# A change to a kernel

A Trainium2 kernel in raw Bass. Each change is traced through the code before it is run; then its result is given, and at the end why.

## The inputs

From the reference program:

~~~python
kernel_name = 'mk_hybrid_d1_jaxref_r4_208a9e'
~~~

The reference program's inputs, by name, type and shape:

~~~text
L0_attn_a_x: float32 [4, 2048, 256]
L0_attn_a_w_qkv: float32 [256, 768]
L0_attn_a_w_proj: float32 [256, 256]
L0_attn_a_b_proj: float32 [256]
L0_attn_b_Wq: float32 [256, 256]
L0_attn_b_Wk: float32 [256, 256]
L0_attn_b_Wv: float32 [256, 256]
L0_attn_b_Wo: float32 [256, 256]
L0_ffn_CB: float32 [256, 256]
L0_ffn_SCB: float32 [256]
L0_ffn_bias: float32 [256]
~~~

## The kernel

This version passes the check below. Parts that the changes do not touch are left out, as marked.

~~~python
from contextlib import ExitStack, contextmanager
import numpy as np
import concourse.bass as bass
from concourse import mybir
F32 = mybir.dt.float32
BF16 = mybir.dt.bfloat16
F32R = mybir.dt.float32r
ALU = mybir.AluOpType
ACT = mybir.ActivationFunctionType
AX = mybir.AxisListType.X
P = 128
B, S, C = 4, 2048, 256
H, D = 16, 16
HG = 4
NG = H // HG
STEPS = B * NG
KC = C // P
QG = 4
GW = S // QG
TG = GW // P
NT = S // P
WIN = 32
WQ = 64
NW = S // WQ
PAD = WIN
SP_ = S + 2 * PAD
X_RING = 8
A_RING = 4
M_RING = 3
RING = 4
PARTS = 3
ROWS = 6 * D
TOPS = 3 * HG
TOP_ROWS = slice(6 * D, 6 * D + 3 * HG)
VW = D + 1
# ... lines 36 to 42 stand in the diff
ROW_LOADS = len(Q_BLOCKS) + len(K_BLOCKS)
UPPER, LOWER = 0, 1
TERMS = [(UPPER, UPPER), (UPPER, LOWER), (LOWER, UPPER)]
PRODUCTS = [(k, *x) for k in range(KC) for x in TERMS]
def constants():
    f = np.float32
    ident = np.eye(P, dtype=f)
    k, q = np.arange(P)[:, None], np.arange(P)[None, :]
    causal_kq = np.where(k > q, NEG, 0.0).astype(f)
    causal_q = np.zeros((P, GW), f)
    causal_q[:, GW - P:] = causal_kq.T
    kk = np.arange(P + 2 * WIN)[None, :]
# ... lines 55 to 62 stand in the diff
    first, last = mid & (k >= WIN), mid & (k < P - WIN)
    n = GW // WQ
    win_k = np.stack([np.concatenate([first] + [mid] * (n - 1), 1), np.concatenate([mid] * n, 1),
                      np.concatenate([mid] * (n - 1) + [last], 1)], 1)
    win_k = np.where(win_k, 0.0, NEG).astype(f)
    own_top = np.zeros((PARTS, HG, HG, S // 2), np.uint32)
    for j in range(HG):
        own_top[:, j, j] = 0x3F803F80
    idx = np.arange(S, dtype=f)
    scale = (f(1.0) / (np.power(f(10000.0), np.arange(0, D, 2, dtype=f) / f(D)) + np.finfo(f).eps)).astype(f)
# ... lines 73 to 84 stand in the diff
    def sb(self, name, shape, dt=F32):
        return self.ctx.enter_context(self.nc.sbuf_tensor(f"{self.tag}_{name}", shape, dt))
    def ps(self, name, shape):
        return self.ctx.enter_context(self.nc.psum_tensor(f"{self.tag}_{name}", shape, F32))
    def sem(self, name):
        s = self.ctx.enter_context(self.nc.semaphore(f"{self.tag}_{name}", num=self.first_sem + len(self.sems)))
        self.sems.append(s)
        return s
    def barrier_and_clear(self):
        nc = self.nc
        first = self.first_sem
        nc.multi_engine_barrier([nc.tensor.engine, nc.vector.engine, nc.scalar.engine, nc.gpsimd.engine,
                                 nc.sync.engine], sems_to_clear=range(first, first + len(self.sems)))
def setup_phase(nc, dram, con, w):
    with ExitStack() as ctx:
        m = Memory(nc, ctx, w["first_sem"], "setup")
        loaded = [m.sem(f"loaded{i}") for i in range(3)]
        cb_scaled, cb_turned, upper_done, done = (m.sem(n) for n in ("cb_scaled", "cb_turned", "upper_done", "done"))
# ... lines 103 to 108 stand in the diff
        turned = m.ps("turned", [P, KC, C])
        def rows(x):
            return x.rearrange("(k p) n -> p k n", p=P)
        def for_all(x):
# ... lines 113 to 123 stand in the diff
                for i, group in enumerate(loads):
                    for dst, src in group:
                        sp.dma_start(dst, src, allow_slow_non_contiguous=True).then_inc(loaded[i], 16)
                for i, group in enumerate(loads):
                    sp.wait_ge(loaded[i], 16 * len(group))
            @block.vector
            def _(dve):
                dve.wait_ge(loaded[1], 16 * len(loads[1]))
                for k in range(KC):
# ... lines 133 to 136 left out
                for i, (name, x, _) in enumerate(splits):
                    dve.wait_ge(upper_done, i + 1)
                    dve.tensor_tensor(w[name][:, LOWER], x[:], w[name][:, UPPER], ALU.subtract).then_inc(done, 1)
                dve.wait_ge(bias_upper, 1)
                dve.tensor_tensor(halves[:, LOWER], full_bias[:], halves[:, UPPER], ALU.subtract).then_inc(bias_lower, 1)
# ... lines 142 to 147 left out
                for i, name in enumerate(("b_proj", "b_ffn")):
                    dve.tensor_tensor(w[name][0:2], picked[:, UPPER, i], picked[:, LOWER, i], ALU.add).then_inc(done, 1)
            @block.scalar
            def _(act):
                for name, x, i in splits:
# ... lines 153 to 156 left out
                    act.activation(w[name][:, UPPER], x[:], ACT.Copy).then_inc(upper_done, 1)
                act.wait_ge(loaded[2], 16 * len(loads[2]))
                act.activation(halves[:, UPPER], full_bias[:], ACT.Copy).then_inc(bias_upper, 1)
# ... lines 160 to 166 left out
            def _(pe):
                pe.wait_ge(loaded[0], 16 * len(loads[0]))
                pe.wait_ge(cb_scaled, KC)
                for k in range(KC):
                    for n in range(KC):
                        last = pe.transpose(turned[:, k, n * P:(n + 1) * P], cb[:, n, k * P:(k + 1) * P], w["ident"][:])
                last.then_inc(cb_turned, 1)
# ... lines 174 to 182 stand in the diff
    kinds = [k for k in "fq" if f"stat_{k}" in lag]
    last_add = "ffn" if has_ffn else "project"
    with ExitStack() as ctx:
        m = Memory(nc, ctx, w["first_sem"], tag)
        X = m.sb("X", [P, X_RING, TG, C])
        power = m.sb("power", [P, TG])
        stats = m.sb("stats", [P, TG, 6])
        mv, var, minus, rstd, shift, xn, xT = {}, {}, {}, {}, {}, {}, {}
# ... lines 191 to 199 left out
        if w_proj is not None:
            y_bank = [m.ps(f"y_bank{k}", [P, 2, C]) for k in range(2)]
        x_in = [m.sem(f"x_in{i}") for i in range(X_RING)]
        x_out = [m.sem(f"x_out{i}") for i in range(X_RING)]
        power_set, ones_set, zeros_set, stats_done = (m.sem(n) for n in ("power_set", "ones_set", "zeros_set", "stats_done"))
        mv_done, var_done, minus_done, rstd_done, shift_done, xn_done, turned, upper_done, halves_done = (
            {k: m.sem(f"{n}_{k}") for k in kinds}
            for n in ("mv_done", "var_done", "minus_done", "rstd_done", "shift_done", "xn_done", "turned", "upper_done", "halves_done"))
        y_done, y_added = m.sem("y_done"), m.sem("y_added")
# ... lines 209 to 214 stand in the diff
            sums_in, inverted, inv_out, scaled = (m.sem(n) for n in ("sums_in", "inverted", "inv_out", "scaled"))
        if w_qkv is not None:
            R = m.sb("R", [P, RING, GW])
            parts = m.sb("parts", [P, RING, PARTS, GW], BF16)
            v_rows = m.sb("v_rows", [P, RING, 2, H, VW])
            QKB = 2 if w_proj is not None else 4
            qk_bank = [m.ps(f"qk_bank{k}", [P, GW]) for k in range(QKB)]
            v_bank = [m.ps(f"v_bank{k}", [P, 2, C]) for k in range(2)]
            qk_done, hi_done, rest_done, mid_done, low_done = (
                m.sem(n) for n in ("qk_done", "hi_done", "rest_done", "mid_done", "low_done"))
            parts_out = [m.sem(f"parts_out{i}") for i in range(RING)]
# ... lines 226 to 235 stand in the diff
        LAST_HEADS = slice((STEPS - 1) * HG, STEPS * HG)
        def last_heads(x):
            return x[LAST_HEADS, :].rearrange("h (x c) -> (h x) c", c=HG * S // P)
        def slots(stages):
            for t in range(NGR + max(lag.values())):
                for stage in stages:
                    if stage in lag and 0 <= t - lag[stage] < NGR:
                        yield stage, t - lag[stage]
        y_uses = [x for x in slots(["project", "ffn"])]
        y_place = {x: 2 * n for n, x in enumerate(y_uses)}
        t_uses = [x for x in slots(["turn_f", "turn_q"])]
        t_place = {x: n for n, x in enumerate(t_uses)}
        with nc.Block() as block:
            @block.sync
            def _(sp):
# ... lines 251 to 253 left out
                def load_inv(g):
                    for k in range(KC):
                        src = attn["inv"].rearrange("(b k h) s -> b k h s", b=B, k=KC)[
                            g // QG, k, :, g % QG * GW:(g % QG + 1) * GW]
                        sp.dma_start(inv[:, g % A_RING, k, :], src.unsqueeze(1).broadcast_to([H // KC, D, GW])
                                     ).then_inc(inv_in[g % A_RING], 16)
                def load_at(g):
                    cols = slice(g % QG * GW, (g % QG + 1) * GW)
                    sp.dma_start(at[:, g % A_RING], attn["out"].rearrange("(b k h) d s -> b (h d) k s", b=B, k=KC)[
                        g // QG, :, :, cols]).then_inc(at_in[g % A_RING], 16)
                def load_x(g):
                    sp.dma_start(X[:, g % X_RING], tokens(src, g)).then_inc(x_in[g % X_RING], 16)
                for g in range(X_RING):
                    if w_proj is not None and g < A_RING:
                        load_at(g)
                        load_inv(g)
# ... lines 270 to 279 stand in the diff
                if windows:
                    sp.wait_ge(zeros_set, 1)
                    for first in (0, PAD + S):
                        sp.dma_start(scr["v"][first:first + PAD], zeros[:]).then_inc(pads_out, 16)
                n_qk = n_v = 0
                for t in range(NGR + max(lag.values()) + 2):
                    g = t - 1
                    if w_proj is not None and 0 <= g < NGR - A_RING:
                        sp.wait_ge(scaled, g + 1)
                        if g + A_RING == (B - 1) * QG:
# ... lines 290 to 296 stand in the diff
                        if 0 <= g < NGR:
                            sp.wait_ge(y_added, y_place[last_add, g] + 2)
                            sp.dma_start(tokens(dst, g), X[:, g % X_RING]).then_inc(x_out[g % X_RING], 16)
                        g -= 1
                    else:
                        g = t - 1 - lag["norm_q"]
                    if 0 <= g < NGR - X_RING:
                        if w_qkv is not None:
# ... lines 305 to 309 left out
                    if 0 <= g < NGR:
                        for i in range(4):
                            sp.wait_ge(low_done, n_qk + 1)
                            sp.wait_ge(mid_done, n_qk + 1)
                            sp.wait_ge(hi_done, n_qk + 1)
                            sp.dma_start(
                                scr["qk"][i // 2][g // QG * 2 + i % 2, :, :, :,
                                                  g % QG * GW:(g % QG + 1) * GW].rearrange("h d p s -> (h d) p s"),
                                parts[:, n_qk % RING]).then_inc(parts_out[n_qk % RING], 16)
# ... lines 319 to 322 left out
                            first = PAD + (g % QG) * GW + i // 2 * 2 * P
                            sp.dma_start(v_of[first:first + 2 * P, g // QG].rearrange("(u p) c -> p u c", p=P),
                                         v_rows[:, n_v % RING].rearrange("p u h c -> p u (h c)")
                                         ).then_inc(v_out[n_v % RING], 16)
# ... lines 327 to 330 left out
                if n_qk:
                    for i in range(RING):
                        sp.wait_ge(parts_out[i], 16 * (n_qk // RING))
                        sp.wait_ge(v_out[i], 16 * (n_v // RING))
# ... lines 335 to 337 left out
            def _(dve):
                n_stat = n_qk = 0
                dve.memset(power[:], -0.5).then_inc(power_set, 1)
                if windows:
                    dve.memset(zeros[:], 0.0).then_inc(zeros_set, 1)
                if w_proj is not None:
                    dve.wait_ge(sums_in, 16)
# ... lines 345 to 351 stand in the diff
                            dve.wait_ge(x_in[g % X_RING], 16 * (g // X_RING + 1))
                        for i in range(2):
                            n = y_place[stage, g] + i
# ... lines 355 to 360 stand in the diff
                            dve.wait_ge(x_in[g % X_RING], 16 * (g // X_RING + 1))
                        else:
                            dve.wait_ge(y_added, y_place[{"f": "project", "q": "ffn"}[k], g] + 2)
                        for i in range(TG):
# ... lines 365 to 373 left out
                    if stage in ("turn_f", "turn_q"):
                        k = stage[-1]
                        for c in range(KC):
                            dve.wait_ge(upper_done[k], KC * g + c + 1)
# ... lines 378 to 399 stand in the diff
                        pool.wait_ge(at_in[g % A_RING], 16 * (g // A_RING + 1))
                        pool.wait_ge(inv_in[g % A_RING], 16 * KC * (g // A_RING + 1))
                        pool.tensor_tensor(at[:, g % A_RING], at[:, g % A_RING], inv[:, g % A_RING],
                                           ALU.mult).then_inc(scaled, 1)
                    if stage in ("rstd_f", "rstd_q"):
                        k = stage[-1]
# ... lines 406 to 408 left out
                        pool.tensor_scalar(var[k][:], mv[k][:, g % 2, :, 1], EPS, None, ALU.add).then_inc(var_done[k], 1)
# ... lines 410 to 420 left out
                    if stage in ("qkv_0", "qkv_1"):
                        for i in range(2):
                            pool.wait_ge(rest_done, n_qk + 1)
                            pool.wait_ge(mid_done, n_qk + 1)
                            if n_qk >= RING:
                                pool.wait_ge(parts_out[n_qk % RING], 16 * (n_qk // RING))
                            pool.tensor_tensor(parts[:, n_qk % RING, 2, :], R[:, n_qk % RING, :], parts[:, n_qk % RING, 1, :],
                                               ALU.subtract).then_inc(low_done, 1)
                            n_qk += 1
# ... lines 430 to 441 stand in the diff
                        act.wait_ge(shift_done[k], g + 1)
                        if g >= 2:
                            act.wait_ge(turned[k], KC * (g - 1))
                        for i in range(TG):
                            act.activation(xn[k][:, g % 2, i, :], X[:, g % X_RING, i, :], ACT.Identity,
                                           bias=shift[k][:, g % 2, i:i + 1], scale=rstd[k][:, g % 2, i:i + 1]
                                           ).then_inc(xn_done[k], 1)
                    if stage in ("turn_f", "turn_q"):
                        k = stage[-1]
                        for c in range(KC):
                            act.wait_ge(turned[k], KC * g + c + 1)
                            if g >= 2:
                                if k == "f":
                                    act.wait_ge(y_done, y_place["ffn", g - 2] + 2)
                                else:
                                    act.wait_ge(qk_done, 4 * (g - 1))
                                    act.wait_ge(v_done, TG // 2 * (g - 1))
# ... lines 459 to 468 stand in the diff
                        def values():
                            nonlocal n_v
                            act.wait_ge(v_done, n_v + 1)
                            if not n_v:
                                act.wait_ge(ones_set, 1)
                            if n_v >= RING:
                                act.wait_ge(v_out[n_v % RING], 16 * (n_v // RING))
                            act.activation(v_rows[:, n_v % RING, :, :, 0:D],
                                           v_bank[n_v % 2][:].rearrange("p u (h d) -> p u h d", h=H),
                                           ACT.Copy).then_inc(v_copied, 1)
                            n_v += 1
                        hi(n_qk)
                        if stage == "qkv_1" and joined:
                            mid(n_qk - 1)
                        hi(n_qk + 1)
                        mid(n_qk)
                        values()
                        if stage == "qkv_1" or not joined:
                            mid(n_qk + 1)
                        n_qk += 2
# ... lines 489 to 501 stand in the diff
                        for i in range(2):
                            n = y_place[stage, g] + i
                            if n >= 2:
                                pe.wait_ge(y_added, n - 1)
                            for x in range(2):
                                bank = y_bank[n % 2][:, x, :]
# ... lines 508 to 521 stand in the diff
                        pe.wait_ge(xn_done[k], TG * (g + 1))
                        n = t_place[stage, g]
                        if n:
                            before, gb = t_uses[n - 1]
                            pe.wait_ge(halves_done[before[-1]], KC * (gb + 1))
                        for c in range(KC):
                            for i in range(TG):
                                last = pe.transpose(t_bank[c][:, i * P:(i + 1) * P],
                                                    xn[k][:, g % 2, i, c * P:(c + 1) * P], w["ident"][:])
                            last.then_inc(turned[k], 1)
                    if stage in ("qkv_0", "qkv_1"):
# ... lines 533 to 545 stand in the diff
                            if i % 2:
                                if n_v >= 2:
                                    pe.wait_ge(v_copied, n_v - 1)
                                for x in range(2):
                                    rows = slice((i // 2 * 2 + x) * P, (i // 2 * 2 + x + 1) * P)
                                    for p, (c, x_half, w_half) in enumerate(PRODUCTS):
                                        last = pe.matmul(v_bank[n_v % 2][:, x, :], xT["q"][:, g % 2, x_half, c, rows],
                                                         w[w_qkv][:, w_half, c, 2 * C:3 * C], start=(p == 0),
                                                         stop=(p == len(PRODUCTS) - 1))
                                last.then_inc(v_done, 1)
                                n_v += 1
        m.barrier_and_clear()
def attention_phase(nc, con, w, scr, tag, windows, score_scale):
    KW = P + 2 * WIN
    QT = NT
    if windows:
        units = [(g, None, None, 0) for g in range(QG)]
    else:
        units = []
        for g in range(QG):
            full, diag = list(range(TG * g)), list(range(TG * g, TG * (g + 1)))
# ... lines 567 to 589 left out
    with ExitStack() as ctx:
        m = Memory(nc, ctx, w["first_sem"], tag)
        QA = m.sb("QA", [P, BUFS, HG, SP_], BF16)
        KA = m.sb("KA", [P, BUFS, HG, SP_], BF16)
        VT = NW if windows else NT
        V_LOADS = VT // NT
        V_BUFS = 1 if windows else 2
        OUTS = HG + 1
# ... lines 598 to 604 stand in the diff
        top_parts = m.sb("top_parts", [P, 2, TG, PARTS, HG], BF16)
        low = m.sb("low", [P, LOWS, GW], BF16)
# ... lines 607 to 613 stand in the diff
            mask_q = m.sb("mask_q", [P, GW])
        junk = m.sb("junk", [P, 2, GW], BF16)
        step_sums = m.sb("step_sums", [P, 2, HG * S // P])
        s_bank = m.ps("s_bank", [P, 2, 2, GW])
        m_bank = [m.ps(f"m_bank{i}", [P, GW]) for i in range(M_RING)]
        o_bank = m.ps("o_bank", [P, GW])
        part_set, o_set, mask_set, mask_q_in, mask_k_in, pads_set, qk_first = (
            m.sem(n) for n in ("part_set", "o_set", "mask_set", "mask_q_in", "mask_k_in", "pads_set", "qk_first"))
        own_in = m.sem("own_in")
        sums_in, inverted, inv_out = m.sem("sums_in"), m.sem("inverted"), m.sem("inv_out")
        qk_in = [m.sem(f"qk_in{k}") for k in range(BUFS)]
        v_in = [m.sem(f"v_in{g}") for g in range(QG)]
        low_in = m.sem("low_in")
        out_done = [m.sem(f"out_done{i}") for i in range(2)]
        s_done, exp_done, pv_done = m.sem("s_done"), m.sem("exp_done"), m.sem("pv_done")
        m_done, m_free, top_done = m.sem("m_done"), m.sem("m_free"), m.sem("top_done")
        neg_done, split_1, split_2, split_3, split_4, top_turned, low_done = (
            m.sem(n) for n in ("neg_done", "split_1", "split_2", "split_3", "split_4", "top_turned", "low_done"))
        o_copied = m.sem("o_copied")
# ... lines 633 to 640 left out
        def load_v(sp, batch, g):
# ... lines 642 to 645 left out
            for i, first in enumerate((0, WQ) if windows else (PAD,)):
                dst = V[:, batch % V_BUFS, g * tiles + i:(g + 1) * tiles:V_LOADS]
                first += g * GW
                sp.dma_start(dst.rearrange("p u h c -> p u (h c)"),
                             src[first:first + GW].rearrange("(u p) c -> p u c", p=P)).then_inc(v_in[g], 16)
# ... lines 651 to 656 left out
        def slots():
            return [(n, (n - LEAD) // U, (n - LEAD) % U) for n in range(STEPS * U + LEAD + 2)]
# ... lines 659 to 689 left out
        def wait_bank(pe, *use):
            n = place[use] - M_RING
            if n >= 0:
                what = ring[n][1]
                pe.wait_ge({"job": m_free, "turn_top": low_done}[what], reads_before[n][what])
        with nc.Block() as block:
            @block.sync
            def _(sp):
# ... lines 698 to 703 left out
                sp.dma_start(mask_q[:].rearrange("p a n -> p (a n)") if windows else mask_q[:],
                             con["win_q" if windows else "causal_q"]).then_inc(mask_q_in, 16)
                load(sp, 0, 0, qk_in[0], (0,), first=EARLY)
                for buf in range(BUFS):
                    sp.dma_start(KA[TOP_ROWS, buf, :, PAD:PAD + S], con["own_top"].bitcast(BF16)).then_inc(own_in, 16)
# ... lines 709 to 713 left out
                for n, k, u in slots():
# ... lines 715 to 722 left out
                    for k, g in copied_in(n):
# ... lines 724 to 728 left out
                        if g % 2:
                            sp.wait_ge(o_copied, k * QG + g + 1)
                            cols = slice((g - 1) * GW, (g + 1) * GW)
                            half = g // 2
                            for j in range(HG):
                                sp.dma_start(scr["out"][k * HG + j, :, cols],
                                    o_sb[32 * j:32 * j + D, half, :]).then_inc(out_done[half], 16)
# ... lines 736 to 742 left out
            def _(pe):
                n_half = n_pv = 0
                def scores(k, u, half):
# ... lines 746 to 755 left out
                    for i in range(2):
                        j = 2 * half + i
                        bank = s_bank[:, n_half % 2, i, :]
                        if windows:
                            v = 0 if g == 0 else 2 if g == QG - 1 else 1
                            pe.matmul(bank, w["ident_b"][:], mask_k[:, v, :], start=True, stop=False)
                            for n in range(GW // WQ):
                                q0 = g * GW + n * WQ
                                last = pe.matmul(bank[:, n * WQ:(n + 1) * WQ], KA[0:ROWS + TOPS, buf, j, q0:q0 + P],
                                                 QA[0:ROWS + TOPS, buf, j, PAD + q0:PAD + q0 + WQ],
                                                 start=False, stop=(n == GW // WQ - 1))
                        else:
                            diag = kb >= TG * g
                            last = pe.matmul(bank[:, off:GW], KA[0:ROWS + TOPS, buf, j, PAD + kb * P:PAD + (kb + 1) * P],
                                             QA[0:ROWS + TOPS, buf, j, PAD + g * GW + off:PAD + (g + 1) * GW],
                                             start=True, stop=not diag)
                            if diag:
                                last = pe.matmul(bank[:, off:off + P], w["ident_b"][:], mask_k[:],
                                                 start=False, stop=True)
                    last.then_inc(s_done, 1)
                    n_half += 1
                def values(k, u):
# ... lines 778 to 780 left out
                    first = u == last_unit.get(g - 1, -1) + 1
# ... lines 782 to 786 left out
                    if first and k * QG + g:
                        pe.wait_ge(o_copied, k * QG + g)
                    if windows:
                        for n in range(GW // WQ):
                            for j in range(HG):
                                last = pe.matmul(o_bank[32 * j:32 * j + VW, n * WQ:(n + 1) * WQ],
                                                 V[:, buf, g * (GW // WQ) + n, k % NG * HG + j, :],
                                                 probs[:, n_pv % 2, j, n * WQ:(n + 1) * WQ], start=True, stop=True)
                    else:
                        for j in range(HG):
                            last = pe.matmul(o_bank[32 * j:32 * j + VW, off:GW], V[:, buf, kb, k % NG * HG + j, :],
                                             probs[:, n_pv % 2, j, off:GW], start=first, stop=(u == last_unit[g]))
                    last.then_inc(pv_done, 1)
                    n_pv += 1
                def maxima(k, i):
# ... lines 802 to 810 left out
                    bank = bank_of(k, "job", i)
                    q_tile = lambda t, j=j: QA[0:ROWS, buf, j, PAD + t * P:PAD + (t + 1) * P]
                    if windows:
                        for x in range(2):
                            last = pe.matmul(bank[:, x * KW:(x + 1) * KW], q_tile(t + x),
                                             KA[0:ROWS, buf, j, (t + x) * P:(t + x) * P + KW], start=True, stop=True)
                    else:
                        for h in range(heads):
                            last = pe.matmul(bank[:, h * n:(h + 1) * n], q_tile(t, j + h),
                                             KA[0:ROWS, buf, j + h, PAD + c * GW:PAD + c * GW + n], start=True, stop=True)
                    last.then_inc(m_done, 1)
                for k, what, x in order:
# ... lines 823 to 828 left out
                    else:
# ... lines 830 to 832 left out
                        for t in range(TG):
                            last = pe.matmul(bank_of(k, what, x)[TOP_ROWS, t * P:(t + 1) * P],
                                             top_parts[:, n % 2, t].rearrange("p r j -> p (r j)"), w["ident_b"][:],
                                             start=True, stop=True)
                        last.then_inc(top_turned, 1)
            @block.scalar
            def _(act):
                load(act, 0, 0, qk_first, (1,), end=EARLY)
                load(act, 0, 0, qk_in[0], (1,), first=EARLY)
                act.dma_start(mask_f, con["win_k" if windows else "causal_kq"]).then_inc(mask_k_in, 16)
                act.wait_ge(mask_k_in, 16)
                act.activation(mask_k[:].rearrange("p a n -> p (a n)") if windows else mask_k[:],
                               mask_f, ACT.Copy).then_inc(mask_set, 1)
                act.wait_ge(mask_set, 1)
                n_half = n_pv = 0
                for slot, k, u in slots():
# ... lines 849 to 859 left out
                    for k, g in copied_in(slot):
# ... lines 861 to 864 left out
                        act.activation(o_sb[:, n // 2 % 2, n % 2 * GW:(n % 2 + 1) * GW], o_bank[:],
                                       ACT.Copy).then_inc(o_copied, 1)
                    for k, g in turned_in(slot):
                        n = k * QG + g
                        act.wait_ge(top_turned, n + 1)
                        if n >= LOWS:
                            act.wait_ge(low_in, n - LOWS + 1)
                        act.activation(low[TOP_ROWS, n % LOWS, :], bank_of(k, "turn_top", g)[TOP_ROWS, :],
                                       ACT.Copy).then_inc(low_done, 1)
            @block.vector
            def _(dve):
                n_job = n_top = 0
                dve.memset(part[:], LOWEST).then_inc(part_set, 1)
# ... lines 878 to 885 left out
                for k in range(STEPS):
                    for u in range(U):
                        if u == INVERT_AT[1] and k >= INVERT_AT[0] + 1:
                            invert(k - INVERT_AT[0] - 1)
                        for i in jobs_at[u]:
                            g, j, t, c, n, heads = jobs[i]
# ... lines 892 to 904 stand in the diff
                                    dve.wait_ge(m_free, n_job - 1)
                                for h in range(heads):
                                    ins = dve.tensor_tensor_reduce(
                                        junk[:, n_job % 2, h * n:(h + 1) * n], bank[:, h * n:(h + 1) * n],
                                        mask_q[:, GW - n:GW], 1.0, LOWEST, ALU.add, ALU.max, part[:, j + h, t, c:c + 1])
                            else:
                                ins = dve.tensor_reduce(part[:, j, t, c:c + 1], bank[:, 0:n], AX, ALU.max)
# ... lines 912 to 923 left out
            def _(pool):
                for X in (QA, KA):
                    pool.memset(X[:, :, :, 0:PAD], 0.0).then_inc(pads_set, 1)
                    pool.memset(X[:, :, :, PAD + S:SP_], 0.0).then_inc(pads_set, 1)
                pool.wait_ge(pads_set, 4)
                def place(n):
                    pool.wait_ge(low_done, n + 1)
# ... lines 931 to 933 left out
                for n in range(QG * STEPS):
# ... lines 935 to 946 left out
                    pool.tensor_tensor(rest[:], neg[:], half[:, :, 0], ALU.subtract).then_inc(split_2, 1)
# ... lines 948 to 950 left out
                    pool.tensor_tensor(half[:, :, 2], rest[:], half[:, :, 1], ALU.subtract).then_inc(split_4, 1)
                    place(n)
        m.barrier_and_clear()
def program(nc, dram, con, out):
    with ExitStack() as ctx:
        def sb(name, shape, dt=F32):
            return ctx.enter_context(nc.sbuf_tensor(name, shape, dt))
# ... lines 958 to 964 stand in the diff
        qk = [nc.dram_tensor(n, (B * 2, H // 2, D, PARTS, S), BF16, kind="Internal").ap() for n in ("q_parts", "k_parts")]
        v = nc.dram_tensor("values", (SP_, B * H * VW), F32, kind="Internal").ap()
        attn = {"out": nc.dram_tensor("attn_out", (B * H, D, S), F32, kind="Internal").ap(),
                **{n: nc.dram_tensor(f"attn_{n}", (B * H, S), F32, kind="Internal").ap() for n in ("sums", "inv")}}
        def rows(x):
            return lambda b: x[b].rearrange("(t p) c -> p t c", p=P)
        setup_phase(nc, dram, con, w)
        token_phase(nc, dram, con, w, {"qk": qk, "v": v}, "first", rows(dram["x"]), None, None, None, None, False,
# ... lines 973 to 981 left out
def kernel(**inputs):
# ... lines 983 to 987 left out
    arrays, dram, con = {}, {}, {}
    for short, name in _INS.items():
        a = _np.ascontiguousarray(inputs[name])
        arrays[f"in_{short}"] = a
        dram[short] = nc.dram_tensor(f"in_{short}", a.shape, _mybir.dt.from_np(a.dtype), kind="ExternalInput").ap()
    for name, a in constants().items():
        arrays[f"const_{name}"] = a
        con[name] = nc.dram_tensor(f"const_{name}", a.shape, _mybir.dt.from_np(a.dtype), kind="ExternalInput").ap()
# ... lines 996 to 999 left out
~~~

## The check

Each version is built for the chip and then run in the instruction-level simulator with its race detector on. The run must end, and the outputs must be finite and agree with the reference within bounds. A version can fail by a data race, a semaphore race, a deadlock, NaN or inf, wrong values, a read of memory that it has not written, or a refusal by the build. The simulator fills memory that was never written with NaN and refuses most reads of bytes that still belong to an earlier tile.

## Change 1, to the kernel above

~~~diff
--- before.py
+++ after.py
@@ -36,7 +36,7 @@
 NEG = -1e30
 LOWEST = -3e38
 EPS = 1e-5
-LOWS = 4
+LOWS = 3
 BUFS = 3
 Q_BLOCKS = [0, 1, 0, 1, 2, 0]
 K_BLOCKS = [0, 0, 1, 1, 0, 2]
@@ -55,8 +55,7 @@
     qq = np.arange(P)[:, None]
     mid = (kk - qq >= 0) & (kk - qq <= 2 * WIN)
     first, last = mid & (kk >= WIN), mid & (kk < P + WIN)
-    win_q = np.stack([np.concatenate([first, mid], 1), np.concatenate([mid, mid], 1),
-                      np.concatenate([mid, last], 1)], 1)
+    win_q = np.stack([first, mid, last], 1)
     win_q = np.where(win_q, 0.0, NEG).astype(f)
     qq = np.arange(WQ)[None, :]
     mid = (k - qq >= 0) & (k - qq <= 2 * WIN)
@@ -73,12 +72,9 @@
     ang = (idx[:, None] * scale[None, :]).astype(f)
     pos = np.stack([np.sin(ang), np.cos(ang)], -1).reshape(S, D).astype(f)
     pos_d = np.ascontiguousarray(pos.T)
-    upper = (pos_d.view(np.uint32) & np.uint32(0xFFFFF000)).view(f)
-    pos_t = np.concatenate([upper, pos_d - upper], 0)
-    spread = np.tile(np.eye(D, dtype=f), (2, P // D))
     return {"ident": ident, "causal_kq": causal_kq, "causal_q": causal_q,
             "win_q": np.ascontiguousarray(win_q.reshape(P, -1)), "win_k": np.ascontiguousarray(win_k.reshape(P, -1)),
-            "pos_t": pos_t, "own_top": own_top.reshape(TOPS, HG, -1).view(f), "spread": np.ascontiguousarray(spread)}
+            "pos_d": pos_d, "own_top": own_top.reshape(TOPS, HG, -1).view(f)}
 class Memory:
     def __init__(self, nc, ctx, first_sem, tag):
         self.nc, self.ctx, self.first_sem, self.tag, self.sems = nc, ctx, first_sem, tag, []
@@ -103,6 +99,7 @@
         cb = m.sb("cb", [P, KC, C])
         scb = m.sb("scb", [P, KC])
         full = {n: m.sb(f"full_{n}", [P, KC, 3 * C]) for n in ("qkv_a", "qkv_b")}
+        full.update({n: m.sb(f"full_{n}", [P, KC, C]) for n in ("proj_a", "proj_b")})
         full_bias, halves, picked = m.sb("full_bias", [2, 2, C]), m.sb("halves", [2, 2, 2, C], F32R), m.sb("picked", [2, 2, 2, C])
         zeroed, bias_upper, bias_lower, bias_picked = (
             m.sem(n) for n in ("zeroed", "bias_upper", "bias_lower", "bias_picked"))
@@ -113,11 +110,12 @@
             return x.rearrange("(o n) -> o n", o=1).broadcast_to([2, C])
         loads = [[(full["qkv_a"][:], rows(dram["w_qkv"])), (w["ident"][:], con["ident"])],
                  [(cb[:], rows(dram["CB"])), (scb[:], dram["SCB"].rearrange("(k p) -> p k", p=P))],
-                 [(w["proj_a"][:], rows(dram["w_proj"])),
+                 [(full["proj_a"][:], rows(dram["w_proj"])),
                   (full["qkv_b"][:, :, 0:C], rows(dram["Wq"])), (full["qkv_b"][:, :, C:2 * C], rows(dram["Wk"])),
-                  (full["qkv_b"][:, :, 2 * C:3 * C], rows(dram["Wv"])), (w["proj_b"][:], rows(dram["Wo"])),
+                  (full["qkv_b"][:, :, 2 * C:3 * C], rows(dram["Wv"])), (full["proj_b"][:], rows(dram["Wo"])),
                   (full_bias[:, 0, :], for_all(dram["b_proj"])), (full_bias[:, 1, :], for_all(dram["b_ffn"]))]]
-        splits = [("qkv_a", full["qkv_a"], 0), ("ffn", turned, None), ("qkv_b", full["qkv_b"], 2)]
+        splits = [("qkv_a", full["qkv_a"], 0), ("ffn", turned, None), ("qkv_b", full["qkv_b"], 2),
+                  ("proj_a", full["proj_a"], 2), ("proj_b", full["proj_b"], 2)]
         with nc.Block() as block:
             @block.sync
             def _(sp):
@@ -174,9 +172,9 @@
         m.barrier_and_clear()
 def token_phase(nc, dram, con, w, scr, tag, src, dst, attn, w_proj, b_proj, has_ffn, w_qkv, pos, windows):
     lag = {(False, True): dict(stat_q=0, rstd_q=1, norm_q=1, turn_q=2, qkv_0=3, qkv_1=3),
-           (True, True): dict(scale_a=0, project=1, stat_f=1, rstd_f=1, norm_f=1, turn_f=2, ffn=3, stat_q=3, rstd_q=4,
-                              norm_q=4, turn_q=5, qkv_0=6, qkv_1=6),
-           (True, False): dict(scale_a=0, project=1, stat_f=1, rstd_f=1, norm_f=2, turn_f=3, ffn=4),
+           (True, True): dict(scale_a=0, split_a=1, project=2, stat_f=2, rstd_f=2, norm_f=2, turn_f=3, ffn=4, stat_q=4,
+                              rstd_q=5, norm_q=5, turn_q=6, qkv_0=7, qkv_1=7),
+           (True, False): dict(scale_a=0, split_a=1, project=2, stat_f=2, rstd_f=2, norm_f=3, turn_f=4, ffn=5),
            }[w_proj is not None, w_qkv is not None]
     NGR = B * QG
     joined = w_proj is not None
@@ -209,6 +207,8 @@
         if w_proj is not None:
             at = m.sb("at", [P, A_RING, KC, GW])
             inv = m.sb("inv", [P, A_RING, KC, GW])
+            at_parts = m.sb("at_parts", [P, 2, 2, KC, GW], F32R)
+            at_upper, at_lower = m.sem("at_upper"), m.sem("at_lower")
             inv_in = [m.sem(f"inv_in{i}") for i in range(A_RING)]
             at_in = [m.sem(f"at_in{i}") for i in range(A_RING)]
             last_sums = m.sb("last_sums", [P, 2, HG * S // P])
@@ -226,10 +226,8 @@
             v_done, v_copied = m.sem("v_done"), m.sem("v_copied")
             v_out = [m.sem(f"v_out{i}") for i in range(RING)]
             if pos:
-                pos_sb = m.sb("pos", [P, S], F32R)
-                spread = m.sb("spread", [P, P], F32R)
-                pos_zero, pos_in, pos_set = m.sem("pos_zero"), m.sem("pos_in"), m.sem("pos_set")
-                pos_full, spread_full = R[:].rearrange("p r n -> p (r n)"), m.sb("spread_full", [P, P])
+                pos_sb = m.sb("pos", [P, S])
+                pos_in, summed = m.sem("pos_in"), m.sem("summed")
             if windows:
                 zeros = m.sb("zeros", [PAD, B * H * VW])
                 pads_out = m.sem("pads_out")
@@ -270,10 +268,8 @@
                     load_x(g)
                     if g == 0 and w_proj is not None:
                         sp.dma_start(last_sums[:, 0], last_heads(attn["sums"])).then_inc(sums_in, 16)
-                    if g == 0 and pos:
-                        sp.wait_ge(pos_zero, 2)
-                        sp.dma_start(pos_full[0:2 * D], con["pos_t"]).then_inc(pos_in, 16)
-                        sp.dma_start(spread_full[0:2 * D], con["spread"]).then_inc(pos_in, 16)
+                    if g == 2 and pos:
+                        sp.dma_start(pos_sb[:], con["pos_d"].unsqueeze(0).broadcast_to([P // D, D, S])).then_inc(pos_in, 16)
                 if w_proj is not None:
                     sp.wait_ge(inverted, 1)
                     sp.dma_start(last_heads(attn["inv"]), last_sums[:, 1]).then_inc(inv_out, 16)
@@ -290,7 +286,7 @@
                             sp.wait_ge(inv_out, 16)
                         load_inv(g + A_RING)
                     if w_proj is not None and 0 <= g - 1 < NGR - A_RING:
-                        sp.wait_ge(y_done, y_place["project", g - 1] + 2)
+                        sp.wait_ge(at_lower, g)
                         load_at(g - 1 + A_RING)
                     if dst:
                         g = t - 1 - lag[last_add]
@@ -345,7 +341,7 @@
                     dve.reciprocal(last_sums[:, 1], last_sums[:, 0]).then_inc(inverted, 1)
                 if w_qkv is not None:
                     dve.memset(v_rows[:], 1.0).then_inc(ones_set, 1)
-                for stage, g in slots(["project", "stat_f", "turn_f", "ffn", "turn_q", "qkv_0", "qkv_1", "stat_q"] if w_proj is not None else
+                for stage, g in slots(["project", "stat_f", "split_a", "turn_f", "ffn", "turn_q", "qkv_0", "qkv_1", "stat_q"] if w_proj is not None else
                                       ["qkv_0", "turn_q", "qkv_1", "stat_q"]):
                     if stage in ("project", "ffn"):
                         if stage == "project":
@@ -355,6 +351,10 @@
                             dve.wait_ge(y_done, n + 1)
                             x = X[:, g % X_RING, 2 * i:2 * i + 2, :]
                             dve.tensor_tensor(x, y_bank[n % 2][:], x, ALU.add).then_inc(y_added, 1)
+                    if stage == "split_a":
+                        dve.wait_ge(at_upper, g + 1)
+                        dve.tensor_tensor(at_parts[:, g % 2, LOWER], at[:, g % A_RING], at_parts[:, g % 2, UPPER],
+                                          ALU.subtract).then_inc(at_lower, 1)
                     if stage in ("stat_f", "stat_q"):
                         k = stage[-1]
                         if w_proj is None:
@@ -378,22 +378,27 @@
                             dve.tensor_tensor(xT[k][:, g % 2, LOWER, c, :], t_bank[c][:], xT[k][:, g % 2, UPPER, c, :],
                                               ALU.subtract).then_inc(halves_done[k], 1)
                     if stage in ("qkv_0", "qkv_1"):
+                        if pos and not n_qk:
+                            dve.wait_ge(pos_in, 16)
+                        if pos:
+                            for n in (n_qk, n_qk + 1):
+                                dve.wait_ge(qk_done, n + 1)
+                                if n >= RING:
+                                    dve.wait_ge(mid_done, n - RING + 1)
+                                    dve.wait_ge(low_done, n - RING + 1)
+                                dve.tensor_tensor(R[:, n % RING, :], qk_bank[n % QKB][:],
+                                                  pos_sb[:, g % QG * GW:(g % QG + 1) * GW], ALU.add).then_inc(summed, 1)
                         for i in range(2):
                             dve.wait_ge(hi_done, n_qk + 1)
-                            if pos and not n_qk:
-                                dve.wait_ge(pos_set, 2)
-                            if n_qk >= RING:
+                            if n_qk >= RING and not pos:
                                 dve.wait_ge(mid_done, n_qk - RING + 1)
                                 dve.wait_ge(low_done, n_qk - RING + 1)
-                            dve.tensor_tensor(R[:, n_qk % RING, :], qk_bank[n_qk % QKB][:], parts[:, n_qk % RING, 0, :],
-                                              ALU.subtract).then_inc(rest_done, 1)
+                            dve.tensor_tensor(R[:, n_qk % RING, :], R[:, n_qk % RING, :] if pos else qk_bank[n_qk % QKB][:],
+                                              parts[:, n_qk % RING, 0, :], ALU.subtract).then_inc(rest_done, 1)
                             n_qk += 1
             @block.gpsimd
             def _(pool):
                 n_qk = 0
-                if pos:
-                    pool.memset(pos_full, 0.0).then_inc(pos_zero, 1)
-                    pool.memset(spread_full[:], 0.0).then_inc(pos_zero, 1)
                 pool.wait_ge(power_set, 1)
                 for stage, g in slots(["rstd_q", "scale_a", "rstd_f", "qkv_0", "qkv_1"]):
                     if stage == "scale_a":
@@ -430,12 +435,13 @@
             @block.scalar
             def _(act):
                 n_qk = n_v = 0
-                if pos:
-                    act.wait_ge(pos_in, 32)
-                    act.activation(pos_sb[:], pos_full, ACT.Copy).then_inc(pos_set, 1)
-                    act.activation(spread[:], spread_full[:], ACT.Copy).then_inc(pos_set, 1)
-                for stage, g in slots(["turn_f", "norm_q", "turn_q", "qkv_0", "qkv_1", "norm_f"] if w_proj is not None else
+                for stage, g in slots(["split_a", "turn_f", "norm_q", "turn_q", "qkv_0", "qkv_1", "norm_f"] if w_proj is not None else
                                       ["qkv_0", "turn_q", "qkv_1", "norm_q"]):
+                    if stage == "split_a":
+                        act.wait_ge(scaled, g + 1)
+                        if g >= 2:
+                            act.wait_ge(y_done, y_place["project", g - 2] + 2)
+                        act.activation(at_parts[:, g % 2, UPPER], at[:, g % A_RING], ACT.Copy).then_inc(at_upper, 1)
                     if stage in ("norm_f", "norm_q"):
                         k = stage[-1]
                         act.wait_ge(rstd_done[k], g + 1)
@@ -459,10 +465,11 @@
                             act.activation(xT[k][:, g % 2, UPPER, c, :], t_bank[c][:], ACT.Copy).then_inc(upper_done[k], 1)
                     if stage in ("qkv_0", "qkv_1"):
                         def hi(n):
-                            act.wait_ge(qk_done, n + 1)
+                            act.wait_ge(summed if pos else qk_done, n + 1)
                             if n >= RING:
                                 act.wait_ge(parts_out[n % RING], 16 * (n // RING))
-                            act.activation(parts[:, n % RING, 0, :], qk_bank[n % QKB][:], ACT.Copy).then_inc(hi_done, 1)
+                            act.activation(parts[:, n % RING, 0, :], R[:, n % RING, :] if pos else qk_bank[n % QKB][:],
+                                           ACT.Copy).then_inc(hi_done, 1)
                         def mid(n):
                             act.wait_ge(rest_done, n + 1)
                             act.activation(parts[:, n % RING, 1, :], R[:, n % RING, :], ACT.Copy).then_inc(mid_done, 1)
@@ -489,13 +496,11 @@
             @block.tensor
             def _(pe):
                 n_qk = n_v = 0
-                if pos:
-                    pe.wait_ge(pos_set, 2)
                 for stage, g in slots(["project", "turn_f", "ffn", "turn_q", "qkv_0", "qkv_1"] if w_proj is not None else
                                       ["qkv_0", "turn_q", "qkv_1"]):
                     if stage in ("project", "ffn"):
                         if stage == "project":
-                            pe.wait_ge(scaled, g + 1)
+                            pe.wait_ge(at_lower, g + 1)
                         else:
                             pe.wait_ge(halves_done["f"], KC * (g + 1))
                         bias = {"project": b_proj, "ffn": "b_ffn"}[stage]
@@ -508,14 +513,10 @@
                                 rows = slice((2 * i + x) * P, (2 * i + x + 1) * P)
                                 if bias:
                                     last = pe.matmul(bank, w["ones"][:], w[bias][:], start=True, stop=False)
-                                if stage == "project":
-                                    for c in range(KC):
-                                        last = pe.matmul(bank, at[:, g % A_RING, c, rows], w[w_proj][:, c, :],
-                                                         start=(c == 0 and not bias), stop=(c == KC - 1))
-                                else:
-                                    for p, (c, x_half, w_half) in enumerate(PRODUCTS):
-                                        last = pe.matmul(bank, xT["f"][:, g % 2, x_half, c, rows], w["ffn"][:, w_half, c, :],
-                                                         start=(p == 0 and not bias), stop=(p == len(PRODUCTS) - 1))
+                                left, right = (at_parts, w[w_proj]) if stage == "project" else (xT["f"], w["ffn"])
+                                for p, (c, x_half, w_half) in enumerate(PRODUCTS):
+                                    last = pe.matmul(bank, left[:, g % 2, x_half, c, rows], right[:, w_half, c, :],
+                                                     start=(p == 0 and not bias), stop=(p == len(PRODUCTS) - 1))
                             last.then_inc(y_done, 1)
                     if stage in ("turn_f", "turn_q"):
                         k = stage[-1]
@@ -533,13 +534,10 @@
                         pe.wait_ge(halves_done["q"], KC * (g + 1))
                         for i in (0, 1) if stage == "qkv_0" else (2, 3):
                             if n_qk >= QKB:
-                                pe.wait_ge(rest_done, n_qk - QKB + 1)
-                            if pos:
-                                pe.matmul(qk_bank[n_qk % QKB][:], spread[:], pos_sb[:, g % QG * GW:(g % QG + 1) * GW],
-                                          start=True, stop=False)
+                                pe.wait_ge(summed if pos else rest_done, n_qk - QKB + 1)
                             for p, (c, x_half, w_half) in enumerate(PRODUCTS):
                                 last = pe.matmul(qk_bank[n_qk % QKB][:], w[w_qkv][:, w_half, c, i * P:(i + 1) * P],
-                                                 xT["q"][:, g % 2, x_half, c, :], start=(p == 0 and not pos),
+                                                 xT["q"][:, g % 2, x_half, c, :], start=(p == 0),
                                                  stop=(p == len(PRODUCTS) - 1))
                             last.then_inc(qk_done, 1)
                             n_qk += 1
@@ -598,7 +596,7 @@
         V = m.sb("V", [P, V_BUFS, VT, H, VW])
         probs = m.sb("probs", [P, 2, HG, GW])
         o_sb = m.sb("o_sb", [P, 2, 2 * GW])
-        part = m.sb("part", [P, HG, QT, QG])
+        part = m.sb("part", [P, HG, QT, 1 if windows else QG])
         top = m.sb("top", [P, 2, HG, TG])
         neg = m.sb("neg", [P, TG, HG])
         rest = m.sb("rest", [P, TG, HG])
@@ -607,7 +605,7 @@
         if windows:
             mask_f = probs[:, 0, 0:3, :].rearrange("p a n -> p (a n)")
             mask_k = m.sb("mask_k", [P, 3, GW], BF16)
-            mask_q = m.sb("mask_q", [P, 3, 2 * KW])
+            mask_q = m.sb("mask_q", [P, 3, KW])
         else:
             mask_f = probs[:, 0, 0, 0:P]
             mask_k = m.sb("mask_k", [P, P], BF16)
@@ -892,13 +890,13 @@
                             bank = bank_of(k, "job", i)
                             dve.wait_ge(m_done, n_job + 1)
                             if windows:
-                                v = 0 if t == 0 else 2 if t == QT - 2 else 1
                                 if n_job >= 2:
                                     dve.wait_ge(m_free, n_job - 1)
                                 for x in range(2):
+                                    v = 0 if t + x == 0 else 2 if t + x == QT - 1 else 1
                                     ins = dve.tensor_tensor_reduce(
                                         junk[:, n_job % 2, x * KW:(x + 1) * KW], bank[:, x * KW:(x + 1) * KW],
-                                        mask_q[:, v, x * KW:(x + 1) * KW], 1.0, LOWEST, ALU.add, ALU.max,
+                                        mask_q[:, v, :], 1.0, LOWEST, ALU.add, ALU.max,
                                         part[:, j, t + x, 0:1])
                             elif c == t // TG:
                                 if n_job >= 2:
@@ -958,7 +956,7 @@
         with nc.semaphore("lowest_free") as lowest:
             first_sem = lowest.num
         w = {"first_sem": first_sem, **{n: sb(n, [P, 2, KC, 3 * C], F32R) for n in ("qkv_a", "qkv_b")},
-             "ffn": sb("ffn", [P, 2, KC, C], F32R), **{n: sb(n, [P, KC, C]) for n in ("proj_a", "proj_b")},
+             **{n: sb(n, [P, 2, KC, C], F32R) for n in ("ffn", "proj_a", "proj_b")},
              **{n: sb(n, [P, C], F32R) for n in ("b_proj", "b_ffn")}, "ones": sb("ones", [P, P], F32R),
              "ident": sb("ident", [P, P]), "ident_b": sb("ident_b", [P, P], BF16)}
         x2 = nc.dram_tensor("x2", (B, S, C), F32, kind="Internal").ap()
~~~

### Trace

1. Hunks in order.
 - `LOWS` goes 4 to 3, which sets the depth of `low`.
 - `win_q` becomes [P, 3, 192].
 - `pos_t` and `spread` give way to `pos_d` [16, 2048].
 - Setup gains `full_proj_a/b` and two more splits.
 - Token lags gain `split_a=1`; every stage after `scale_a` moves by one.
 - New names are `at_parts`, `at_upper`, `at_lower` and `summed`. `pos_sb` becomes F32, and `pos_zero`, `pos_set` and `spread` go.
 - SP loads pos at g == 2 and gates `load_at` on `at_lower`.
 - DVE and ACT gain `split_a`; DVE adds pos into `R`; `hi` reads `R` when pos.
 - PE projects from `at_parts` and drops the spread matmul.
 - The windowed attention has smaller `part` and `mask_q`.
 - `proj_a/b` become [P, 2, KC, C] F32R.

2. Space in windowed attention.
 - `QA` and `KA` take 2*3*4*2112*2 = 101376, `V` 34816, `probs` 16384, `o_sb` 8192.
 - `top`, `neg`, `rest` and `top_parts` take 448, `low` 3*1024 = 3072, `mask_k` 3072, `mask_q` 3*192*4 = 2304, `part` 256, `junk` 2048, `step_sums` 512. Sum: 172480.
 - Persistent `w`: 24576 for qkv, 12288 for ffn and proj, 2048 for biases, 512 + 512 + 256. Sum: 40192.
 - The total is 212672 against 208 KiB = 212992. The old total was also 212672: `w` grew 4096, while `low`, `mask_q` and `part` shrank 1024 + 2304 + 768 = 4096.
 - Unwindowed, masks and part take 3328 where windowed takes 5632, so that phase is smaller.

3. Space in the middle token phase.
 - X 32768, two `xn` 16384 and two `xT` 32768 (shapes inferred from use), `at`, `inv` and `at_parts` 49152, `R` 8192, `parts` 12288, `v_rows` 8704, `last_sums` 512. Sum: 160768.
 - With `w` this is 200960. `pos_sb` adds 8192 and `zeros` adds 64*17*4 = 4352.
 - Either one fits: 209152 or 205312, plus a few hundred bytes of statistics. Both together give 213504, over 212992.
 - The call arguments are in lines left out. This stays an open risk.

4. Setup splits. Each new split reads `full["proj_a"]` or `full["proj_b"]`, written by loads of group 2, whose length stays 7. ACT increments `upper_done` per split, and DVE waits `i + 1`, up to 5. The ACT wait keyed on `i` is in lines left out; `qkv_b` uses the same key 2. If `done` is waited on at all, that wait is unseen. Full [P, KC, C] matches `w[name][:, UPPER]`.

5. Does `at_parts` slot reuse race?
 - g = 0: ACT waits `scaled` 1 and writes UPPER; DVE waits `at_upper` 1 and writes LOWER; PE waits `at_lower` 1.
 - g = 2 reuses slot 0: ACT waits `y_done >= y_place["project", 0] + 2`, so both halves of project 0 are finished. PE ran those only after `at_lower` 1, so the DVE read of UPPER is covered too.
 - DVE's LOWER write follows through `at_upper` 3. For g = 15 the wait names project 13. Ordered throughout.

6. Is the `at` ring safe? SP at t has g = t-1, waits `at_lower >= g`, then loads g-1+4 into the slot of g-1. `at_lower` g means splits 0..g-1 are complete, and DVE's split implies ACT's read and Pool's multiply. At t = 2, g = 1: one split is awaited, and group 4 goes to slot 0. The last load is for g-1 = 11, group 15, after 12 splits.

7. Can the new order deadlock?
 - At iteration t, ACT `split_a` handles t-1; Pool scaled that group in iteration t-1, before its own `rstd_f` and low work. Its other wait, project t-3, ran at iteration t-1.
 - DVE's project t-2 needs PE's project t-2, which needs `at_lower` t-1, issued by DVE in iteration t-1. `stat_f` before `split_a` waits on nothing later.
 - All later lags move together, so turn, ffn and norm keep their distances, and `y_place` order matches PE and DVE order.
 - SP's `at_lower` t-1 is met in iteration t-1. X loads: joined, group t+2 is loaded at t and added at t+4; without qkv, group t+1 at t and added at t+3. No cycle appears.

8. Pos load. `pos_d` is broadcast to [8, 16, 2048] into 128 rows, so row h*16+d gets `pos_d[d]`. `load_inv` writes [128, 512] from [8, 16, 512] in the same form. The removed `spread` column j selected j % 16, the same map. One DMA increments by 16 and DVE waits 16. All waits on `pos_set` and `pos_zero` are removed with their increments.

9. `R` with pos.
 - DVE waits `qk_done` n+1, reads one PSUM and one SBUF operand (within the Trainium skill's rule of at most one PSUM input), writes `R`, and increments `summed`. ACT `hi` waits `summed`.
 - Is DVE reading back its own `R` stale? The DVE page warns that same-engine order is no fence. Here DVE waits `hi_done` n+1, which ACT issues only after `summed` n+1, so the write is complete. The same wait orders the in-place overwrite after ACT's read.
 - n = 4 reuses slot 0: waits are `mid_done` 1 and `low_done` 1. n = 5 waits 2 of each, n = 7 waits 4, n = 63 waits 60.

10. Does summing two ahead hang?
 - At `qkv_0` of group 1, DVE needs `mid` 0 and 1; joined ACT issues `mid(1)` in group 0's `qkv_1`. At `qkv_1` it needs mids 2 and 3, both issued at the end of that earlier `qkv_1`. Pool's lows follow.
 - PE with `QKB` = 2 waits `summed` n-1 before reusing a bank, and DVE gives that before waiting on any `hi`. PE issues products i = 0 and 1 before its `v_copied` wait. It proceeds.
 - With pos only DVE reads `qk_bank`, so `summed` frees it without a bank conflict. Without pos, `rest_done` still covers both readers.

11. Project matmul. `left[:, g % 2, x_half, c, rows]` is [128, 128] F32R and `right[:, w_half, c, :]` is [128, 256] F32R, both written by ACT or DVE as F32R. `start` is p == 0 without bias, `stop` is p == 5. The two halves of `y_bank` are sequential groups, so clearing bits in the second does not hurt the finished first. The dropped lower-by-lower term is tiny, as already in ffn.

12. `LOWS` = 3. ACT for n >= 3 waits `low_in` n-2. Pool calls `place(n)` inside iteration n and there waits `low_done` n+1, so only one or two entries are live. The body of `place` is partly left out.

13. Masks. t is even: t+x = 0 takes first, t+x = 15 takes last, all others mid, exactly the pairs of the old table. The DMA moves 3*192 = 576 per row on both sides. `part[..., 0:1]` is the only windowed write; its reader is left out, and a slice past column 0 there would fail.

14. Weighing. No printed line shows a fault. The riskiest new access is DVE re-reading `R` in place, closed by `dve.wait_ge(hi_done, n_qk + 1)` together with `act.wait_ge(summed ...)`. The exactly compensated attention budget suggests space was fitted with care, though the middle phase's flags stay unseen. The forecast is a pass, with a build refusal over space as the main alternative.

Verdict before the run: it passes the check (chance of passing: 79 in 100).

### Result

The version passed the check. It also gave the right result on a Trainium2 chip.

## Why change 1 passed

A near version was refused by the build:

~~~text
AssertionError: ran out of SBUF while allocating tensor window_mask_q (dt.float32[128, 3, 384]); need 4608B, have 3232B (base=226112, top=229344)
  line 996, in kernel: program(nc, dram, con, out)
  line 973, in program: attention_phase(nc, con, w, {"qk": qk, "v": v, **attn}, "window", True, D ** -0.5)
  line 609, in attention_phase: mask_q = m.sb("mask_q", [P, 3, 2 * KW])
  line 83, in sb: return self.ctx.enter_context(self.nc.sbuf_tensor(f"{self.tag}_{name}", shape, dt))
~~~

From that version to this one:

~~~diff
--- before.py
+++ after.py
@@ -37,5 +37,5 @@
 LOWEST = -3e38
 EPS = 1e-5
-LOWS = 4
+LOWS = 3
 BUFS = 3
 Q_BLOCKS = [0, 1, 0, 1, 2, 0]
@@ -56,6 +56,5 @@
     mid = (kk - qq >= 0) & (kk - qq <= 2 * WIN)
     first, last = mid & (kk >= WIN), mid & (kk < P + WIN)
-    win_q = np.stack([np.concatenate([first, mid], 1), np.concatenate([mid, mid], 1),
-                      np.concatenate([mid, last], 1)], 1)
+    win_q = np.stack([first, mid, last], 1)
     win_q = np.where(win_q, 0.0, NEG).astype(f)
     qq = np.arange(WQ)[None, :]
@@ -598,5 +597,5 @@
         probs = m.sb("probs", [P, 2, HG, GW])
         o_sb = m.sb("o_sb", [P, 2, 2 * GW])
-        part = m.sb("part", [P, HG, QT, QG])
+        part = m.sb("part", [P, HG, QT, 1 if windows else QG])
         top = m.sb("top", [P, 2, HG, TG])
         neg = m.sb("neg", [P, TG, HG])
@@ -607,5 +606,5 @@
             mask_f = probs[:, 0, 0:3, :].rearrange("p a n -> p (a n)")
             mask_k = m.sb("mask_k", [P, 3, GW], BF16)
-            mask_q = m.sb("mask_q", [P, 3, 2 * KW])
+            mask_q = m.sb("mask_q", [P, 3, KW])
         else:
             mask_f = probs[:, 0, 0, 0:P]
@@ -892,11 +891,11 @@
                             dve.wait_ge(m_done, n_job + 1)
                             if windows:
-                                v = 0 if t == 0 else 2 if t == QT - 2 else 1
                                 if n_job >= 2:
                                     dve.wait_ge(m_free, n_job - 1)
                                 for x in range(2):
+                                    v = 0 if t + x == 0 else 2 if t + x == QT - 1 else 1
                                     ins = dve.tensor_tensor_reduce(
                                         junk[:, n_job % 2, x * KW:(x + 1) * KW], bank[:, x * KW:(x + 1) * KW],
-                                        mask_q[:, v, x * KW:(x + 1) * KW], 1.0, LOWEST, ALU.add, ALU.max,
+                                        mask_q[:, v, :], 1.0, LOWEST, ALU.add, ALU.max,
                                         part[:, j, t + x, 0:1])
                             elif c == t // TG:
~~~

The tightest place is SBUF in the windowed attention phase. Making `proj_a` and `proj_b` `[P, 2, KC, C]` adds 4096 bytes per partition to `w`, which lives through every phase.

The near version has that growth but keeps the old `LOWS`, `part` and `mask_q`. Its message says `window_mask_q` needs 4608 bytes with 3232 left, at base 226112. The printed shapes allocated before it sum to 209600, so 16512 bytes are taken besides them. `junk` (2048) and `step_sums` (512) still had to follow: 7168 needed, 3936 short.

The differing lines free 4096:
- `LOWS = 3` frees 1024.
- `1 if windows else QG` frees 768.
- `mask_q` as `[P, 3, KW]` frees 2304.

By this count the passing version ends at 229184 below the top of 229344, with 160 bytes spare.

The smaller mask stays correct because `v = 0 if t + x == 0 else 2 if t + x == QT - 1 else 1` picks one tile's mask, matching the new `win_q`. For `LOWS = 3`, the printed `act.wait_ge(low_in, n - LOWS + 1)` follows the constant; the increment of `low_in` is not printed.

The deciding rule is the allocator's limit in the message. The skill page gives only about 208 KiB usable.

The trace in hindsight. Step 2 decided it: the 212672 total and the 4096-for-4096 exchange both recount correctly.

Its limit, "against 208 KiB = 212992", is 160 too high by the message. 229344 less the 16512 not in its sum leaves 212832, so the spare is 160, not 320.

Step 13 says `part[..., 0:1]` "is the only windowed write". False: `dve.memset(part[:], LOWEST)` writes it too.

The pass settles step 3's doubt (its 213504 case cannot be what was built) and step 13's about the unseen reader of `part`. Steps 3, 4, 12 and 13 lean on left-out lines: call flags, waits keyed on `i`, `place`, and even `t`.

To carry over. When a buffer that lives through all phases grows, re-add in bytes the fullest phase, including tensors allocated after the largest ones, and check that each shrunken table's indexing changed with its shape.
